# A change to a kernel

A Trainium2 kernel in raw Bass. Each change is traced through the code before it is run; then its result is given, and at the end why.

## The inputs

From the reference program:

~~~python
kernel_name = 'mk_conv_seq_d1_conv_nchw64_c0af1e'
_drawn_inputs = setup_inputs
def setup_inputs(seed: int = 0):
    np.random.seed(seed)
    _w = jnp.asarray
    def _rec_inputs():
        import jax
        import jax.numpy as jnp
        _gk = jax.random.key(seed)
        x = -0.000125 + 0.9999 * jax.random.normal(jax.random.fold_in(_gk, 1), (2, 64, 512, 512), jnp.float32)
        return x
    x = _rec_inputs()
    def _L0_conv_setup():
        import jax, jax.numpy as jnp
        import numpy as np
        from jax import lax
        _REC_LO = np.array([0.23037781330885523, 0.7148465705525415, 0.6308807679295904, -0.02798376941698385, -0.18703481171888114, 0.030841381835986965, 0.032883011666982945, -0.010597401784997278], dtype=np.float32)
        _DEC_LO = _REC_LO[::-1].copy()
        _DEC_HI = (_REC_LO * np.array([-1.0, 1.0] * 4, dtype=np.float32)).copy()
        _FLEN = 8
        _K = 0.1
        _LN_EPS = 1e-05
        def _dwt_last(x):
            pad = [(0, 0)] * (x.ndim - 1) + [(_FLEN - 1, _FLEN - 1)]
            xe = jnp.pad(x, pad, mode='symmetric')[..., 1:]
            L = xe.shape[-1]
            lhs = xe.reshape(-1, 1, L)
            rhs = jnp.stack([jnp.asarray(_DEC_LO[::-1]), jnp.asarray(_DEC_HI[::-1])])[:, None, :]
            y = lax.conv_general_dilated(lhs, rhs, window_strides=(2,), padding='VALID')
            y = y.reshape(x.shape[:-1] + (2, y.shape[-1]))
            return (y[..., 0, :], y[..., 1, :])
        def _dwt_axis(x, axis):
            x = jnp.swapaxes(x, axis, -1)
            a, d = _dwt_last(x)
            return (jnp.swapaxes(a, axis, -1), jnp.swapaxes(d, axis, -1))
        key = jax.random.key(seed)
        k1, k2, k3 = jax.random.split(key, 3)
        B, C, H, W = (2, 64, 512, 512)
        x = jax.random.normal(k1, (B, C, H, W), dtype=jnp.float32)
        conv_w = jax.random.normal(k2, (C, C), dtype=jnp.float32) * (1.0 / np.sqrt(C))
        conv_b = jax.random.normal(k3, (C,), dtype=jnp.float32) * 0.01
        ln_w = jnp.ones((C,), dtype=jnp.float32)
        ln_b = jnp.zeros((C,), dtype=jnp.float32)
        return {'x': x, 'conv_w': conv_w, 'conv_b': conv_b, 'ln_w': ln_w, 'ln_b': ln_b}
    _L0_conv_all = _L0_conv_setup()
    _L0_conv_in = {k: v for k, v in _L0_conv_all.items() if k in ('conv_w', 'conv_b', 'ln_w', 'ln_b', )}
    del _L0_conv_all
    return {
        "x": x,
        "L0_conv_conv_w": _L0_conv_in["conv_w"],
        "L0_conv_conv_b": _L0_conv_in["conv_b"],
        "L0_conv_ln_w": _L0_conv_in["ln_w"],
        "L0_conv_ln_b": _L0_conv_in["ln_b"],
    }
def setup_inputs(seed=0):
    import zlib
    import numpy as np
    out = dict(_drawn_inputs(seed))
    spreads = {'L0_conv_ln_w': (1.0, 0.2), 'L0_conv_ln_b': (0.0, 0.1)}
    factors = {'L0_conv_conv_b': 5.937}
    for name, (base, spread) in spreads.items():
        noise = np.random.default_rng([zlib.crc32(name.encode()), seed]).standard_normal(out[name].shape)
        drawn = base * np.exp(spread * noise) if base else spread * noise
        out[name] = jnp.asarray(drawn.astype(out[name].dtype))
    for name, factor in factors.items():
        out[name] = (out[name] * factor).astype(out[name].dtype)
    return out
~~~

## The kernel

This version passes the check below.

~~~python
from contextlib import ExitStack
import concourse.bass as bass
from concourse import mybir
import numpy as np
F32 = mybir.dt.float32
F32R = mybir.dt.float32r
ALU = mybir.AluOpType
ACT = mybir.ActivationFunctionType
AX = mybir.AxisListType
B, C, H, W = 2, 64, 512, 512
P = 128
NIMG = B * C
TAPS = 8
L = (H + TAPS - 1) // 2
NB = H // P
BW = P // 2 + 3
HALF = P + 3
LAP = 2 * HALF - L
K_GATE = 0.1
LN_EPS = 1e-5
GATE_ONE = 1.0 + 1e-8 / K_GATE ** 2
MB = 88
MSTART = [0, MB, 2 * HALF - MB]
MPAD = L + 2
SEG = [(0, 172), (172, 170), (342, 170)]
SEGLOW = [0, 86, L - MB]
PAIRS = L + 1
RG = 4
TPS = B * RG
STEPS = PAIRS // RG
TRIPS = STEPS // 2
WCOLS = 2 * RG
VB = 4
LOW = P // VB // 2
M_LAG = 3
Z_LAG = 5
LAG = TPS + 6
def filter_bands():
    lo = np.array([0.23037781330885523, 0.7148465705525415, 0.6308807679295904, -0.02798376941698385,
                   -0.18703481171888114, 0.030841381835986965, 0.032883011666982945,
                   -0.010597401784997278], dtype=np.float32)
    hi = (lo * np.array([-1.0, 1.0] * 4, dtype=np.float32))[::-1]
    full = np.zeros((2, L, H), np.float32)
    for f, taps in enumerate((lo, hi)):
        for n in range(L):
            for k in range(TAPS):
                i = 2 * n - (TAPS - 2) + k
                i = -1 - i if i < 0 else 2 * H - 1 - i if i >= H else i
                full[f, n, i] += taps[k]
    bands = np.zeros((P, NB, 2, BW), np.float32)
    for q in range(NB):
        bands[:, q] = full[:, q * BW - 3 * q:q * BW - 3 * q + BW, q * P:(q + 1) * P].transpose(2, 0, 1)
    return bands
def lerp(n):
    s = (n + 0.5) * L / H - 0.5
    i = int(np.floor(s))
    f = s - i
    return i, (0.0 if i < 0 else 1.0 if i + 1 >= L else 1.0 - f), (1.0 if i < 0 else 0.0 if i + 1 >= L else f)
def column_upsampler():
    up = np.zeros((MB, W), np.float32)
    for (w0, n), low in zip(SEG, SEGLOW):
        for w in range(w0, w0 + n):
            i, a, b = lerp(w)
            for k, v in ((i, a), (i + 1, b)):
                if v:
                    up[k - low, w] = v
    return up
def first_row(pair):
    return (8097 * pair - 2000) // 4096
def row_weights():
    f = np.zeros((2, C, PAIRS, 2), np.float32)
    seen = np.zeros(H, int)
    for pair in range(PAIRS):
        for g in range(2):
            h = tile_row(pair) + g
            i, a, b = lerp(h)
            if i + 1 == pair:
                seen[h] += 1
                f[0, :, pair, g], f[1, :, pair, g] = -a, -b
    assert (seen == 1).all()
    return f.reshape(P, 2 * PAIRS)
def tile_row(pair):
    return 0 if pair == 0 else H - 2 if pair == PAIRS - 1 else first_row(pair)
def selectors():
    p = np.arange(P)
    mean = np.zeros((P, TPS // VB, P // VB), np.float32)
    spread = np.zeros((P, TPS, P), np.float32)
    for v in range(TPS // VB):
        for at in (0, LOW):
            mean[p, v, at + 2 * v + p // C] = 1.0 / C
    for t in range(TPS):
        for at in (0, LOW):
            spread[at + P // VB * (t % VB) + 2 * (t // VB) + p // C, t, p] = 1.0
    minus_low = -(p % (P // VB) >= LOW).astype(np.float32)[:, None]
    return mean, spread, minus_low
def build(nc, x, conv_wt, conv_b, ln_w, ln_b, c_bands, c_up, c_rows, c_mean, c_spread, c_low, out):
    m_dram = nc.dram_tensor("m_scratch", (NIMG, MPAD, L), F32, kind="Internal").ap()
    x_img = x.rearrange("b c (q p) w -> (b c) p q w", p=P)
    x_rows_of = x.rearrange("b c h w -> b h c w")
    out_rows_of = out.rearrange("b c h w -> b h c w")
    with ExitStack() as ctx:
        def sb(name, shape, dt=F32):
            return ctx.enter_context(nc.sbuf_tensor(name, shape, dt))
        def sem(name):
            return ctx.enter_context(nc.semaphore(name))
        bands = sb("bands", [P, NB, 2, BW])
        up_in = sb("up_in", [MB, W])
        up_w = sb("up_w", [MB, W], F32R)
        rows_f = sb("rows_f", [P, 2 * PAIRS])
        mean_sel = sb("mean_sel", [P, TPS // VB, P // VB])
        spread_sel = sb("spread_sel", [P, TPS, P], F32R)
        minus_low = sb("minus_low", [P, 1])
        gate_one = sb("gate_one", [P, 1])
        ln_eps = sb("ln_eps", [P, 1])
        zero_row = sb("zero_row", [P, L])
        w_t = sb("w_t", [P, C])
        w_sum = sb("w_sum", [P, 1])
        w_cent = sb("w_cent", [P, C])
        b_rows = sb("b_rows", [P, C])
        b_sum = sb("b_sum", [P, 1])
        b_col = sb("b_col", [P, 1])
        b_cent = sb("b_cent", [P, 1])
        b_scaled = sb("b_scaled", [P, 1])
        lnw_col = sb("lnw_col", [P, 1])
        lnb_col = sb("lnb_col", [P, 1])
        rec = sb("rec", [MB, 2, 3, L])
        resid = sb("resid", [MB, 3, L])
        scaled = sb("scaled", [MB, 3, L])
        x_rows = sb("x_rows", [P, 2, B, RG // 2, 2, W])
        m_out = sb("m_out", [MB, 2, 3, L])
        m_rows = sb("m_rows", [P, 2, B, RG, L])
        w_rows = sb("w_rows", [P, 2, WCOLS, C])
        q_hi = sb("q_hi", [MB, 2, 3, P], F32R)
        q_lo = sb("q_lo", [MB, 2, 3, P], F32R)
        y_sq = sb("y_sq", [P, 2 * VB, W])
        y = sb("y", [P, 2, TPS, W])
        z = sb("z", [P, 2, TPS, W])
        def part(tensor, rows, at, shape):
            dims = [chr(ord("a") + i) for i in range(len(tensor.shape) - 1)]
            flat = tensor[:].rearrange(f"p {' '.join(dims)} -> p ({' '.join(dims)})")
            n = int(np.prod(shape))
            to = [chr(ord("a") + i) for i in range(len(shape))]
            ap = flat[0:rows, at:at + n].rearrange(f"p ({' '.join(to)}) -> p {' '.join(to)}",
                                                   **dict(zip(to[:-1], shape[:-1])))
            return ap, at + n
        x_in, _ = part(y, P, 0, (2, NB, W))
        hfilt, _ = part(x_rows, P, 2 * TPS * W - 2 * NB * 2 * 2 * HALF, (2, NB, 2, 2 * HALF))
        spread_in, _ = part(x_rows, P, 0, (TPS, P))
        sq, _ = part(y_sq, MB, 0, (3, 2, L))
        uv, at = part(z, MB, 0, (2, 3, 2, L))
        det, at = part(z, MB, at, (2, 3, L))
        energy, at = part(z, MB, at, (3, L))
        logd, _ = part(z, MB, at, (3, L))
        var = sb("var", [P, W])
        lvar = sb("lvar", [P, W])
        r_try = sb("r_try", [P, W])
        vr = sb("vr", [P, W])
        vrr = sb("vrr", [P, W])
        rstd = sb("rstd", [P, W])
        r_hi = sb("r_hi", [P, W], F32R)
        r_parts = sb("r_parts", [P, 2, W], F32R)
        banks = ctx.enter_context(nc.psum_tensor("banks", [P, 8, 512], F32))
        bands_in = sem("bands_in")
        const_in = sem("const_in")
        cleared = sem("cleared")
        pads_out = sem("pads_out")
        dve_chain = sem("dve_chain")
        ready = sem("ready")
        x_landed = [sem(f"x_landed{i}") for i in range(2)]
        m_stored = [sem(f"m_stored{i}") for i in range(2)]
        h_done = sem("h_done")
        h_act = sem("h_act")
        h_dve = sem("h_dve")
        folded = sem("folded")
        w_done = sem("w_done")
        uv_done = sem("uv_done")
        sq_done = sem("sq_done")
        det_done = sem("det_done")
        energy_done = sem("energy_done")
        log_done = sem("log_done")
        rec_done = sem("rec_done")
        resid_done = sem("resid_done")
        scaled_done = sem("scaled_done")
        m_done = sem("m_done")
        xr_landed = [[sem(f"xr_landed{i}{b}") for b in range(B)] for i in range(2)]
        mr_landed = [[sem(f"mr_landed{i}{b}") for b in range(B)] for i in range(2)]
        z_stored = [sem(f"z_stored{b}") for b in range(B)]
        wr_done = sem("wr_done")
        q_done = sem("q_done")
        qhi_done = sem("qhi_done")
        q_copied = sem("q_copied")
        y_done = sem("y_done")
        ysq_done = sem("ysq_done")
        y_copied = sem("y_copied")
        v_done = sem("v_done")
        var_done = sem("var_done")
        lvar_done = sem("lvar_done")
        rtry_done = sem("rtry_done")
        vr_done = sem("vr_done")
        vrr_done = sem("vrr_done")
        rstd_done = sem("rstd_done")
        rhi_done = sem("rhi_done")
        r_done = sem("r_done")
        bc_done = sem("bc_done")
        norm_done = sem("norm_done")
        relu_done = [sem(f"relu_done{b}") for b in range(B)]
        NCONST = 10
        WREADY = 1
        block = ctx.enter_context(nc.Block())
        def h_bank(col_block):
            pair = banks[:, 2 * (col_block % 2):2 * (col_block % 2) + 2, 0:2 * HALF]
            return pair.rearrange("p h (f n) -> p h f n", f=2)
        def w_bank(row_block):
            return banks[0:MB, 4 + 2 * (row_block % 2):6 + 2 * (row_block % 2), 0:L]
        def q_bank(t):
            return banks[0:MB, t % 2, 0:3 * P].rearrange("p (s m) -> p s m", s=3)
        def y_bank(t):
            return banks[:, 2 + t % 4, :]
        v_bank = banks[:, 6, :]
        def z_tile(k):
            return z[:, k // TPS % 2, k % TPS, :]
        bc_bank = banks[:, 7, :]
        @block.sync
        def _(sp):
            def load_image(i, u):
                sp.dma_start(x_in[:, u], x_img[i]).then_inc(x_landed[u], 16)
            sp.dma_start(bands[:], c_bands).then_inc(bands_in, 16)
            load_image(0, 0)
            for dst, src in ((up_in[:], c_up), (rows_f[:], c_rows),
                             (mean_sel[:], c_mean), (spread_in, c_spread), (minus_low[:], c_low)):
                sp.dma_start(dst, src).then_inc(const_in, 16)
            sp.dma_start(w_t[:], bass.AP(conv_wt.tensor, 0, [[0, 2], [C, C], [1, C]])).then_inc(const_in, 16)
            for col, src in ((b_col, conv_b), (lnw_col, ln_w), (lnb_col, ln_b)):
                sp.dma_start(col[:], bass.AP(src.tensor, 0, [[0, 2], [1, C], [1, 1]])).then_inc(const_in, 16)
            sp.dma_start(b_rows[:], bass.AP(conv_b.tensor, 0, [[0, P], [1, C]])).then_inc(const_in, 16)
            sp.wait_ge(cleared, 1)
            sp.dma_start(m_dram[:, 0, :], zero_row[:]).then_inc(pads_out, 16)
            sp.dma_start(m_dram[:, MPAD - 1, :], zero_row[:]).then_inc(pads_out, 16)
            load_image(1, 1)
            def store_m(i2, u):
                sp.wait_ge(m_done, 2 * i2 + u + 1)
                for k, at, rows, n in ((0, 0, MB, 0), (1, 0, P - MB, MB),
                                       (1, HALF - MB, L - MB - P, P), (2, 0, MB, L - MB)):
                    sp.dma_start(m_dram[2 * i2 + u, 1 + n:1 + n + rows, :],
                                 m_out[at:at + rows, u, k, :]).then_inc(m_stored[u], 16)
            def images(p, store=True):
                for u in range(2):
                    sp.wait_ge(h_done, 8 * p + NB * u - NB)
                    load_image(2 * p + u, u)
                    if store:
                        store_m(p - M_LAG, u)
            for p in range(1, M_LAG):
                images(p, store=False)
            with sp.Fori(M_LAG, NIMG // 2) as p:
                images(p)
            def load_x(step, u, t):
                b, r = t // RG, t % RG
                pair = RG * step + r
                low = tile_row(pair) if isinstance(step, int) else first_row(pair)
                if not (isinstance(step, int) and step < 2):
                    sp.wait_ge(y_done, TPS * step - 2 * TPS + t + 1)
                sp.dma_start(x_rows[r % 2 * C:(r % 2 + 1) * C, u, b, r // 2],
                             x[b, :, bass.ds(low, 2), :]).then_inc(xr_landed[u][b], 16)
            def load_m(step, u, b):
                if not (isinstance(step, int) and step < 2):
                    sp.wait_ge(q_done, TPS * step - 2 * TPS + RG * b + RG)
                for s in range(2):
                    src = m_dram[b * C:(b + 1) * C, bass.ds(RG * step + s, RG), :]
                    sp.dma_start(m_rows[s * C:(s + 1) * C, u, b], src).then_inc(mr_landed[u][b], 16)
            for t in range(RG):
                load_x(0, 0, t)
            sp.wait_ge(pads_out, 32)
            for u in range(2):
                sp.wait_ge(m_stored[u], 4 * 16 * (C // 2))
            for u in range(2):
                load_m(u, u, 0)
            for i2 in range(NIMG // 2 - M_LAG, NIMG // 2 - 1):
                for u in range(2):
                    store_m(i2, u)
            sp.wait_ge(w_done, 3 * (NIMG - 1))
            for t in range(RG, TPS):
                load_x(0, 0, t)
            sp.wait_ge(w_done, 3 * NIMG)
            for t in range(TPS):
                load_x(1, 1, t)
            for u in range(2):
                store_m(NIMG // 2 - 1, u)
            for u in range(2):
                sp.wait_ge(m_stored[u], 4 * 16 * (NIMG // 2))
            for u in range(2):
                load_m(u, u, 1)
            def step(n, u):
                for t in range(TPS):
                    if t % RG == 0:
                        load_m(n, u, t // RG)
                    load_x(n, u, t)
            for n in range(2, 6):
                step(n, n % 2)
            with sp.Fori(3, TRIPS) as p:
                for u in range(2):
                    step(2 * p + u, u)
            step(STEPS - 1, 0)
        @block.gpsimd
        def _(pool):
            def store_z(step, u, j):
                b, r = j % B, j // B
                t = RG * b + r
                pool.wait_ge(relu_done[b], 16 * RG * step + 16 * (r + 1))
                if not (isinstance(step, int) and step == 0 and r == 0):
                    pool.wait_ge(z_stored[b], 32 * RG * step + 32 * r)
                low, halves = first_row(RG * step + r), (0, 1)
                if isinstance(step, int):
                    low = tile_row(RG * step + r)
                    if RG * step + r == PAIRS - 1:
                        halves = (1,)
                for g in halves:
                    pool.dma_start(out[b, :, bass.ds(low + g, 1), :].rearrange("c h w -> c (h w)"),
                                   z[g * C:(g + 1) * C, u, t, :]).then_inc(z_stored[b], 32 // len(halves))
            def step(n, u):
                for j in range(TPS):
                    store_z(n, u, j)
            step(0, 0)
            step(1, 1)
            with pool.Fori(1, TRIPS) as p:
                for u in range(2):
                    step(2 * p + u, u)
            step(STEPS - 1, 0)
            for b in range(B):
                pool.wait_ge(z_stored[b], 32 * PAIRS)
        @block.tensor
        def _(pe):
            def h_filters(i2, u, first=False):
                pe.wait_ge(x_landed[u], 16 * i2 + 16)
                for q in range(NB):
                    if not (first and q < 2):
                        done = 8 * i2 + NB * u + q - 1
                        pe.wait_ge(h_act, done)
                        pe.wait_ge(h_dve, done)
                    o = h_bank(q)
                    for k in range(NB):
                        n = 64 * (k % 2)
                        last = nc.tensor.matmul(o[:, k // 2, :, n:n + BW], x_in[:, u, k, q * P:(q + 1) * P],
                                                bands[:, k], start=(k % 2 == 0), stop=(k % 2 == 1),
                                                skip_group_check=True)
                    last.then_inc(h_done, 1)
            def w_filters(i2, u, first=False):
                pe.wait_ge(folded, 2 * i2 + u + 1)
                for k in range(3):
                    if not (first and k < 2):
                        done = 6 * i2 + 3 * u + k - 1
                        pe.wait_ge(uv_done, done)
                    o = w_bank(3 * u + k)
                    for f in range(2):
                        for q in range(NB):
                            last = nc.tensor.matmul(o[:, f, 64 * q:64 * q + BW],
                                                    hfilt[:, u, q, 1 - f, MSTART[k]:MSTART[k] + MB],
                                                    bands[:, q, f, :], start=(q == 0), stop=(q == NB - 1),
                                                    skip_group_check=True)
                    last.then_inc(w_done, 1)
            pe.wait_ge(bands_in, 16)
            h_filters(0, 0, first=True)
            h_filters(0, 1)
            w_filters(0, 0, first=True)
            h_filters(1, 0)
            w_filters(0, 1)
            with pe.Fori(1, NIMG // 2 - 1) as p:
                h_filters(p, 1)
                w_filters(p, 0)
                h_filters(p + 1, 0)
                w_filters(p, 1)
            h_filters(NIMG // 2 - 1, 1)
            w_filters(NIMG // 2 - 1, 0)
            w_filters(NIMG // 2 - 1, 1)
            def conv_m(p, k):
                p, k = p + k // (2 * TPS), k % (2 * TPS)
                u, b, r = k // TPS, k % TPS // RG, k % RG
                if r == 0:
                    pe.wait_ge(mr_landed[u][b], 2 * 16 * p + 2 * 16)
                if k % TPS == 0:
                    pe.wait_ge(wr_done, 2 * p + u + 1)
                if not (isinstance(p, int) and p == 0 and k < 2):
                    pe.wait_ge(q_copied, 2 * TPS * p + k - 1)
                for s in range(3):
                    last = nc.tensor.matmul(q_bank(k)[:, s, :], m_rows[:, u, b, r, SEGLOW[s]:SEGLOW[s] + MB],
                                            w_rows[:, u, 2 * r:2 * r + 2, :].rearrange("p g c -> p (g c)"),
                                            start=True, stop=True)
                last.then_inc(q_done, 1)
            def conv_x_ready(p, k):
                u, b, r = k // TPS, k % TPS // RG, k % RG
                if r == 0:
                    pe.wait_ge(xr_landed[u][b], 16 * RG * p + 16 * RG)
                if not (isinstance(p, int) and p == 0 and k < 4):
                    pe.wait_ge(y_copied, 2 * TPS * p + k - 2)
            def conv_x(k):
                u, b, r = k // TPS, k % TPS // RG, k % RG
                for g in range(2):
                    for t in range(2):
                        rows = slice(t * C, (t + 1) * C)
                        nc.tensor.matmul(y_bank(k + t)[g * C:(g + 1) * C, :], w_cent[rows, :],
                                         x_rows[rows, u, b, r // 2, g, :],
                                         start=True, stop=False, skip_group_check=True)
            def up(p, k):
                o = y_bank(k)
                pe.wait_ge(q_copied, 2 * TPS * p + k + 1)
                for s, (w0, n) in enumerate(SEG):
                    for part in (q_hi, q_lo):
                        last = nc.tensor.matmul(o[:, w0:w0 + n], part[:, k % 2, s, :], up_w[:, w0:w0 + n],
                                                start=False, stop=(s == 2 and part is q_lo), skip_group_check=True)
                last.then_inc(y_done, 1)
            def variances(p, k):
                u, v = (k % (2 * TPS)) // TPS, k % TPS // VB
                pe.wait_ge(ysq_done, 2 * TPS * p + k + VB)
                if v == 0 and not (isinstance(p, int) and p == 0 and k < TPS):
                    pe.wait_ge(var_done, 2 * p + k // TPS)
                for t in range(VB):
                    rows = slice(P // VB * t, P // VB * (t + 1))
                    last = nc.tensor.matmul(v_bank[rows, :], mean_sel[:, v, :], y_sq[:, (k + t) % (2 * VB), :],
                                            start=(v == 0), stop=(v == TPS // VB - 1))
                last.then_inc(v_done, 1)
            def spread(p, k, first=False):
                u, t = (k % (2 * TPS)) // TPS, k % TPS
                if t == 0:
                    pe.wait_ge(r_done, 2 * p + k // TPS + 1)
                if not (first and k < 1):
                    pe.wait_ge(norm_done, 2 * TPS * p + k)
                nc.tensor.matmul(bc_bank, spread_sel[:, t, :], r_parts[:, u, :],
                                 start=True, stop=True).then_inc(bc_done, 1)
            def trip(p, first=False, last=False):
                tiles = TPS if last else 2 * TPS
                for k in range(tiles):
                    if k % VB == 2 and not (first and k == 2):
                        variances(p, k - 2 - VB)
                    if k % 2 == 0:
                        conv_x_ready(p, k)
                    if not (last and k == tiles - 1):
                        conv_m(p, k + 1)
                    if k % 2 == 0:
                        conv_x(k)
                    if not (first and k < LAG):
                        spread(p, k - LAG, first)
                    up(p, k)
            pe.wait_ge(ready, WREADY)
            for bank_user in (h_act, h_dve):
                pe.wait_ge(bank_user, NB * NIMG)
            pe.wait_ge(uv_done, 3 * NIMG)
            conv_m(0, 0)
            trip(0, first=True)
            with pe.Fori(1, TRIPS) as p:
                trip(p)
            trip(TRIPS, last=True)
            variances(TRIPS, TPS - VB)
            for k in range(TPS - LAG, TPS):
                spread(TRIPS, k)
        @block.scalar
        def _(act):
            nc.scalar.preload_act_table_set("natural_log_exp_and_others")
            act.wait_ge(cleared, 1)
            def copy_h(i2, u, q):
                act.wait_ge(h_done, 8 * i2 + NB * u + q + 1)
                if q == 0 and not (isinstance(i2, int) and i2 == 0):
                    act.wait_ge(w_done, 6 * i2 + 3 * u - 3)
                nc.scalar.copy(hfilt[:, u, q, :, 0:HALF], h_bank(q)[:, 0]).then_inc(h_act, 1)
            def copy_uv(i2, u, k):
                act.wait_ge(w_done, 6 * i2 + 3 * u + k + 1)
                if k == 0 and not (isinstance(i2, int) and i2 == 0):
                    act.wait_ge(det_done, 2 * i2 + u - 1)
                    act.wait_ge(sq_done, 2 * i2 + u - 1)
                nc.scalar.copy(uv[:, u, k], w_bank(3 * u + k)).then_inc(uv_done, 1)
            def squares(i2, u):
                act.wait_ge(uv_done, 6 * i2 + 3 * u + 3)
                if not (isinstance(i2, int) and i2 == 0 and u == 0):
                    act.wait_ge(energy_done, 2 * i2 + u)
                nc.scalar.activation(sq, uv[:, u], ACT.Square, scale=1.0 / K_GATE).then_inc(sq_done, 1)
            def log(i2, u):
                act.wait_ge(energy_done, 2 * i2 + u + 1)
                if not (isinstance(i2, int) and i2 == 0 and u == 0):
                    act.wait_ge(rec_done, 2 * i2 + u)
                nc.scalar.activation(logd, energy, ACT.Ln, bias=gate_one[0:MB, :]).then_inc(log_done, 1)
            def exp(i2, u):
                act.wait_ge(log_done, 2 * i2 + u + 1)
                if not (isinstance(i2, int) and i2 == 0):
                    act.wait_ge(m_done, 2 * i2 + u - 1)
                nc.scalar.activation(rec[:, u], logd, ACT.Exp, scale=-1.0).then_inc(rec_done, 1)
            def step(i2, u, before=True, after=True):
                n2, b2, v = i2 + u, i2 - 1 + u, 1 - u
                for q in range(NB):
                    if after:
                        copy_h(n2, v, q)
                    if before and q == 1:
                        squares(b2, v)
                for k in range(3):
                    copy_uv(i2, u, k)
                    if before and k == 0:
                        log(b2, v)
                    if before and k == 1:
                        exp(b2, v)
            for q in range(NB):
                copy_h(0, 0, q)
            step(0, 0, before=False)
            step(0, 1)
            step(1, 0)
            step(1, 1)
            with act.Fori(2, NIMG // 2 - 1) as p:
                step(p, 0)
                step(p, 1)
            step(NIMG // 2 - 1, 0)
            step(NIMG // 2 - 1, 1, after=False)
            squares(NIMG // 2 - 1, 1)
            log(NIMG // 2 - 1, 1)
            exp(NIMG // 2 - 1, 1)
            def copy_q(p, k):
                act.wait_ge(q_done, 2 * TPS * p + k + 1)
                if not (isinstance(p, int) and p == 0 and k < 2):
                    act.wait_ge(y_done, 2 * TPS * p + k - 1)
                nc.scalar.copy(q_hi[:, k % 2], q_bank(k)).then_inc(qhi_done, 1)
            def square_y(p, k):
                act.wait_ge(y_done, 2 * TPS * p + k + 1)
                if k % VB == 0 and not (isinstance(p, int) and p == 0 and k < 2 * VB):
                    act.wait_ge(v_done, 2 * TPS // VB * p + k // VB - 1)
                nc.scalar.activation(y_sq[:, k % (2 * VB), :], y_bank(k), ACT.Square, bias=b_cent[:]
                                     ).then_inc(ysq_done, 1)
                if not (isinstance(p, int) and p == 0):
                    act.wait_ge(norm_done, 2 * TPS * p + k - 2 * TPS + 1)
                nc.scalar.activation(y[:, k // TPS, k % TPS, :], y_bank(k), ACT.Identity, scale=lnw_col[:],
                                     bias=b_scaled[:]).then_inc(y_copied, 1)
            def first_rsqrt(n, u, first):
                act.wait_ge(v_done, TPS // VB * n + TPS // VB)
                if not first:
                    act.wait_ge(rstd_done, n)
                nc.scalar.activation(lvar[:], v_bank, ACT.Ln, bias=ln_eps[:]).then_inc(lvar_done, 1)
                act.wait_ge(lvar_done, n + 1)
                nc.scalar.activation(r_try[:], lvar[:], ACT.Exp, scale=-0.5).then_inc(rtry_done, 1)
            def trip(p, first=False, last=False):
                tiles = TPS if last else 2 * TPS
                for k in range(tiles):
                    if not (last and k == tiles - 1):
                        copy_q(p, k + 1)
                    if k % TPS == 2 and not (first and k == 2):
                        first_rsqrt(2 * p + k // TPS - 1, 1 - k // TPS, first)
                    if k >= 1:
                        square_y(p, k - 1)
                    elif not first:
                        square_y(p - 1, 2 * TPS - 1)
            act.wait_ge(ready, WREADY)
            copy_q(0, 0)
            trip(0, first=True)
            with act.Fori(1, TRIPS) as p:
                trip(p)
            trip(TRIPS, last=True)
            square_y(TRIPS, TPS - 1)
            first_rsqrt(STEPS - 1, 0, False)
        @block.vector
        def _(dve):
            nc.vector.memset(gate_one[:], GATE_ONE)
            nc.vector.memset(ln_eps[:], LN_EPS)
            nc.vector.memset(zero_row[:], 0.0).then_inc(cleared, 1)
            def copy_h(i2, u, q):
                dve.wait_ge(h_done, 8 * i2 + NB * u + q + 1)
                if q == 0 and not (isinstance(i2, int) and i2 == 0):
                    dve.wait_ge(w_done, 6 * i2 + 3 * u - 3)
                nc.vector.tensor_copy(hfilt[:, u, q, :, HALF:2 * HALF], h_bank(q)[:, 1]).then_inc(h_dve, 1)
            def fold(i2, u):
                dve.wait_ge(h_act, 8 * i2 + NB * u + NB)
                dve.wait_ge(h_dve, 8 * i2 + NB * u + NB)
                both = hfilt[:, u, :, :, HALF:HALF + LAP]
                nc.vector.tensor_tensor(both, both, hfilt[:, u, :, :, HALF - LAP:HALF], ALU.add).then_inc(folded, 1)
            def detail(i2, u):
                dve.wait_ge(uv_done, 6 * i2 + 3 * u + 3)
                if not (isinstance(i2, int) and i2 == 0):
                    dve.wait_ge(scaled_done, 2 * i2 + u - 1)
                nc.vector.tensor_tensor(det[:, u], uv[:, u, :, 0, :], uv[:, u, :, 1, :], ALU.add).then_inc(det_done, 1)
            def energies(i2, u):
                dve.wait_ge(sq_done, 2 * i2 + u + 1)
                if not (isinstance(i2, int) and i2 == 0 and u == 0):
                    dve.wait_ge(resid_done, 2 * i2 + u)
                nc.vector.tensor_tensor(energy, sq[:, :, 0, :], sq[:, :, 1, :], ALU.add).then_inc(energy_done, 1)
            def gate(i2, u, part):
                n = 2 * i2 + u + 1
                if part == 0:
                    dve.wait_ge(rec_done, n)
                    nc.vector.scalar_tensor_tensor(resid[:], energy, GATE_ONE, rec[:, u],
                                                   ALU.add, ALU.mult).then_inc(resid_done, 1)
                if part == 1:
                    dve.wait_ge(resid_done, n)
                    dve.wait_ge(det_done, n)
                    nc.vector.scalar_tensor_tensor(scaled[:], resid[:], -2.0, det[:, u],
                                                   ALU.add, ALU.mult).then_inc(scaled_done, 1)
                if part == 2:
                    dve.wait_ge(scaled_done, n)
                    if not (isinstance(i2, int) and i2 == 0):
                        dve.wait_ge(m_stored[u], 4 * 16 * i2)
                    nc.vector.tensor_tensor(m_out[:, u], scaled[:], rec[:, u], ALU.mult).then_inc(m_done, 1)
            def step(i2, u, before=True, after=True):
                n2, b2, v = i2 + u, i2 - 1 + u, 1 - u
                two_before = not (isinstance(i2, int) and i2 == 0)
                for q in range(NB):
                    if after:
                        copy_h(n2, v, q)
                    if two_before and q == 1:
                        gate(i2 - 1, u, 0)
                    if before and q == 2:
                        energies(b2, v)
                if after:
                    fold(n2, v)
                if before:
                    detail(b2, v)
                if two_before:
                    gate(i2 - 1, u, 1)
                    gate(i2 - 1, u, 2)
            for q in range(NB):
                copy_h(0, 0, q)
            fold(0, 0)
            dve.wait_ge(const_in, 16 * NCONST)
            nc.vector.tensor_copy(spread_sel[:], spread_in)
            nc.vector.tensor_copy(up_w[:], up_in[:])
            nc.vector.reduce_sum(w_sum[:], w_t[:], AX.X)
            nc.vector.reduce_sum(b_sum[:], b_rows[:], AX.X).then_inc(dve_chain, 1)
            dve.wait_ge(dve_chain, 1)
            nc.vector.scalar_tensor_tensor(w_cent[:], w_sum[:].to_broadcast([P, C]), -1.0 / C, w_t[:],
                                           ALU.mult, ALU.add)
            nc.vector.scalar_tensor_tensor(b_cent[:], b_sum[:], -1.0 / C, b_col[:], ALU.mult, ALU.add
                                           ).then_inc(dve_chain, 1)
            dve.wait_ge(dve_chain, 2)
            nc.vector.tensor_tensor(b_scaled[:], b_cent[:], lnw_col[:], ALU.mult).then_inc(ready, 1)
            step(0, 0, before=False)
            step(0, 1)
            step(1, 0)
            step(1, 1)
            with dve.Fori(2, NIMG // 2 - 1) as p:
                step(p, 0)
                step(p, 1)
            step(NIMG // 2 - 1, 0)
            step(NIMG // 2 - 1, 1, after=False)
            for part in range(3):
                gate(NIMG // 2 - 1, 0, part)
            energies(NIMG // 2 - 1, 1)
            detail(NIMG // 2 - 1, 1)
            for part in range(3):
                gate(NIMG // 2 - 1, 1, part)
            def row_weights_of(p, u, first=False):
                if not first:
                    dve.wait_ge(q_done, 2 * TPS * p + TPS * u - TPS)
                f = rows_f[:, bass.ds((2 * p + u) * WCOLS, WCOLS)]
                nc.vector.tensor_tensor(w_rows[:, u], f.unsqueeze(2).to_broadcast([P, WCOLS, C]),
                                        w_cent[:].unsqueeze(1).to_broadcast([P, WCOLS, C]),
                                        ALU.mult).then_inc(wr_done, 1)
            def relu(p, k):
                dve.wait_ge(norm_done, 2 * TPS * p + k + 1)
                zt = z_tile(k)
                nc.vector.tensor_scalar(zt, zt, lnb_col[:], 0.0, ALU.add, ALU.max
                                        ).then_inc(relu_done[k % TPS // RG], 16)
            def split_q(p, k):
                dve.wait_ge(qhi_done, 2 * TPS * p + k + 1)
                if not (isinstance(p, int) and p == 0 and k < 2):
                    dve.wait_ge(y_done, 2 * TPS * p + k - 1)
                nc.vector.tensor_tensor(q_lo[:, k % 2], q_bank(k), q_hi[:, k % 2].bitcast(F32),
                                        ALU.subtract).then_inc(q_copied, 1)
            def read_variance(n, u, first):
                dve.wait_ge(lvar_done, n + 1)
                if not first:
                    dve.wait_ge(vr_done, n)
                nc.vector.tensor_scalar(var[:], v_bank, LN_EPS, None, ALU.add).then_inc(var_done, 1)
            def newton(n, part):
                if part == 0:
                    dve.wait_ge(rtry_done, n + 1)
                    dve.wait_ge(var_done, n + 1)
                    nc.vector.tensor_tensor(vr[:], var[:], r_try[:], ALU.mult).then_inc(vr_done, 1)
                if part == 1:
                    dve.wait_ge(vr_done, n + 1)
                    nc.vector.scalar_tensor_tensor(vrr[:], vr[:], -0.5, r_try[:],
                                                   ALU.mult, ALU.mult).then_inc(vrr_done, 1)
                if part == 2:
                    dve.wait_ge(vrr_done, n + 1)
                    nc.vector.scalar_tensor_tensor(rstd[:], vrr[:], 1.5, r_try[:],
                                                   ALU.add, ALU.mult).then_inc(rstd_done, 1)
            def split_r(n, u, part):
                if part == 0:
                    dve.wait_ge(rstd_done, n + 1)
                    if not (isinstance(n, int) and n == 0):
                        dve.wait_ge(r_done, n)
                    nc.vector.tensor_copy(r_hi[:], rstd[:]).then_inc(rhi_done, 1)
                if part == 1:
                    dve.wait_ge(rhi_done, n + 1)
                    if not (isinstance(n, int) and n < 2):
                        dve.wait_ge(bc_done, TPS * (n - 1))
                    nc.vector.scalar_tensor_tensor(r_parts[:, u, :], r_hi[:].bitcast(F32), minus_low[:], rstd[:],
                                                   ALU.mult, ALU.add).then_inc(r_done, 1)
            def normalise(p, k):
                k2, step = k % (2 * TPS), 2 * p + k // TPS
                dve.wait_ge(bc_done, 2 * TPS * p + k + 1)
                dve.wait_ge(y_copied, 2 * TPS * p + k + 1)
                if not (isinstance(step, int) and step < 2):
                    dve.wait_ge(z_stored[k2 % TPS // RG], 32 * RG * step + 32 * (k2 % RG + 1) - 32 * 2 * RG)
                nc.vector.tensor_tensor(z_tile(k), bc_bank, y[:, k2 // TPS, k2 % TPS, :], ALU.mult).then_inc(norm_done, 1)
            def trip(p, first=False, last=False):
                tiles = TPS if last else 2 * TPS
                for k in range(tiles):
                    u, at = k // TPS, k % TPS
                    n = 2 * p + u - 1
                    stats = not (first and k < TPS)
                    if not (last and k == tiles - 1):
                        split_q(p, k + 1)
                    if stats and at == 2:
                        read_variance(n, 1 - u, first)
                    if stats and at == 4:
                        split_r(n, 1 - u, 0)
                    if k >= LAG:
                        normalise(p, k - LAG)
                    elif not first:
                        normalise(p - 1, k - LAG + 2 * TPS)
                    if stats and at == 2:
                        newton(n, 0)
                        newton(n, 1)
                    if stats and at == 3:
                        newton(n, 2)
                    if stats and at == 4:
                        split_r(n, 1 - u, 1)
                    if at == 1 and not last:
                        row_weights_of(p + u, 1 - u, first and u == 0)
                    if k >= LAG:
                        relu(p, k - LAG)
                    elif not first:
                        relu(p - 1, k - LAG + 2 * TPS)
            row_weights_of(0, 0, first=True)
            split_q(0, 0)
            trip(0, first=True)
            trip(1)
            with dve.Fori(2, TRIPS) as p:
                trip(p)
            trip(TRIPS, last=True)
            read_variance(STEPS - 1, 0, False)
            for part in range(3):
                newton(STEPS - 1, part)
            for part in range(2):
                split_r(STEPS - 1, 0, part)
            for k in range(TPS - LAG, TPS):
                normalise(TRIPS, k)
                relu(TRIPS, k)
_INS = ['x', 'L0_conv_conv_w', 'L0_conv_conv_b', 'L0_conv_ln_w', 'L0_conv_ln_b']
_OUTS = [((B, C, H, W), 'float32')]
def kernel(**inputs):
    import numpy as _np
    import concourse.bacc as _bacc
    from concourse import mybir as _mybir
    from concourse.bass_utils import run_bass_kernel_spmd as _run
    nc = _bacc.Bacc("TRN2", target_bir_lowering=False, num_devices=1)
    arrays, args = {}, []
    given = [(name, inputs[name]) for name in _INS]
    given[1] = ("conv_w_transposed", _np.asarray(given[1][1]).T)
    mean, spread, minus_low = selectors()
    given += [("bands", filter_bands()), ("up", column_upsampler()), ("rows", row_weights()),
              ("mean", mean), ("spread", spread), ("minus_low", minus_low)]
    for name, a in given:
        a = _np.ascontiguousarray(a)
        arrays[f"in_{name}_dram"] = a
        args.append(nc.dram_tensor(f"in_{name}_dram", a.shape, _mybir.dt.from_np(a.dtype), kind="ExternalInput").ap())
    for i, (shape, dtype) in enumerate(_OUTS):
        dt = _mybir.dt.from_np(_np.dtype(dtype))
        args.append(nc.dram_tensor(f"out_{i}_dram", shape, dt, kind="ExternalOutput").ap())
    build(nc, *args)
    r = _run(nc, [arrays], core_ids=[0])
    got = tuple(r.results[0][f"out_{i}_dram"] for i in range(len(_OUTS)))
    return got[0]
~~~

## The check

Each version is built for the chip and then run in the instruction-level simulator with its race detector on. The run must end, and the outputs must be finite and agree with the reference within bounds. A version can fail by a data race, a semaphore race, a deadlock, NaN or inf, wrong values, a read of memory that it has not written, or a refusal by the build. The simulator fills memory that was never written with NaN and refuses most reads of bytes that still belong to an earlier tile. The race detector takes semaphore waits and drains, with what follows from them, as order. Queue order serves between TensorE's matmuls and transposes, except in the row-tile case below; on another engine it does not order a compute instruction's write after an earlier compute instruction's read, whatever the distance. It also counts as data races, when nothing orders them, two engines on one PSUM bank and 32-partition quadrant, reads included; two matmuls from different row tiles of one tiling mode into one bank and quadrant; and two Pool instructions in which different Q7 cores both read or both write the same 16 partitions, the cores being counted from each operand's start partition. A wait on an engine's compute instruction covers its earlier compute instructions. Most reads of SBUF or PSUM bytes last written under another tensor's name are refused, padding included.

## Change 1, to the kernel above

~~~diff
--- before.py
+++ after.py
@@ -184,7 +184,7 @@
         m_done = sem("m_done")
         xr_landed = [[sem(f"xr_landed{i}{b}") for b in range(B)] for i in range(2)]
         mr_landed = [[sem(f"mr_landed{i}{b}") for b in range(B)] for i in range(2)]
-        z_stored = [sem(f"z_stored{b}") for b in range(B)]
+        z_stored = [[[sem(f"z_stored{g}{b}{i}") for i in range(2)] for b in range(B)] for g in range(2)]
         wr_done = sem("wr_done")
         q_done = sem("q_done")
         qhi_done = sem("qhi_done")
@@ -302,20 +302,24 @@
             step(STEPS - 1, 0)
         @block.gpsimd
         def _(pool):
+            def stored_before(g, b, step, r):
+                if not (isinstance(step, int) and RG * step + r < 0):
+                    pool.wait_ge(z_stored[g][b][r % 2], 16 * (RG // 2) * step + 16 * (r // 2) + 16)
+            def store_row(g, b, step, r, u):
+                pair = RG * step + r
+                low = tile_row(pair) if isinstance(pair, int) else first_row(pair)
+                t = RG * b + r % RG
+                pool.dma_start(out[b, :, bass.ds(low + g, 1), :].rearrange("c h w -> c (h w)"),
+                               z[g * C:(g + 1) * C, u if r >= 0 else 1 - u, t, :]
+                               ).then_inc(z_stored[g][b][r % 2], 16)
             def store_z(step, u, j):
                 b, r = j % B, j // B
-                t = RG * b + r
+                if not (isinstance(step, int) and step == 0 and r == 0):
+                    stored_before(1, b, step, r - 2)
+                    stored_before(0, b, step, r - 3)
+                    store_row(0, b, step, r - 1, u)
                 pool.wait_ge(relu_done[b], 16 * RG * step + 16 * (r + 1))
-                if not (isinstance(step, int) and step == 0 and r == 0):
-                    pool.wait_ge(z_stored[b], 32 * RG * step + 32 * r)
-                low, halves = first_row(RG * step + r), (0, 1)
-                if isinstance(step, int):
-                    low = tile_row(RG * step + r)
-                    if RG * step + r == PAIRS - 1:
-                        halves = (1,)
-                for g in halves:
-                    pool.dma_start(out[b, :, bass.ds(low + g, 1), :].rearrange("c h w -> c (h w)"),
-                                   z[g * C:(g + 1) * C, u, t, :]).then_inc(z_stored[b], 32 // len(halves))
+                store_row(1, b, step, r, u)
             def step(n, u):
                 for j in range(TPS):
                     store_z(n, u, j)
@@ -326,7 +330,9 @@
                     step(2 * p + u, u)
             step(STEPS - 1, 0)
             for b in range(B):
-                pool.wait_ge(z_stored[b], 32 * PAIRS)
+                for i in range(2):
+                    pool.wait_ge(z_stored[0][b][i], 16 * ((PAIRS - i) // 2))
+                    pool.wait_ge(z_stored[1][b][i], 16 * (PAIRS // 2))
         @block.tensor
         def _(pe):
             def h_filters(i2, u, first=False):
@@ -690,7 +696,10 @@
                 dve.wait_ge(bc_done, 2 * TPS * p + k + 1)
                 dve.wait_ge(y_copied, 2 * TPS * p + k + 1)
                 if not (isinstance(step, int) and step < 2):
-                    dve.wait_ge(z_stored[k2 % TPS // RG], 32 * RG * step + 32 * (k2 % RG + 1) - 32 * 2 * RG)
+                    r = k2 % RG
+                    for g in range(2):
+                        dve.wait_ge(z_stored[g][k2 % TPS // RG][r % 2],
+                                    16 * (RG // 2) * step + 16 * (r // 2 + 1) - 16 * RG)
                 nc.vector.tensor_tensor(z_tile(k), bc_bank, y[:, k2 // TPS, k2 % TPS, :], ALU.mult).then_inc(norm_done, 1)
             def trip(p, first=False, last=False):
                 tiles = TPS if last else 2 * TPS
~~~

### Trace

1. Hunks in order.
 - Semaphores: `z_stored[b]` (2) becomes `z_stored[g][b][i]` (8), indexed by row half, batch and pair parity.
 - Pool stores: `stored_before` and `store_row` are new. At pair r the queue now stores half g=0 of pair r-1, then half g=1 of pair r. The special case for the last pair is gone. Buffers are `z` and DRAM `out`.
 - Pool tail waits: four per batch.
 - `normalise` on VectorE: one wait becomes two, one per half.

2. Constants: L = 519//2 = 259, PAIRS = 260, STEPS = 65, TRIPS = 32, RG = 4, TPS = 8. Pool runs steps 0 and 1 as Python ints, steps 2..63 in `pool.Fori(1, TRIPS)`, then step 64. The semaphore total comes to roughly 60, against the 256 on the core, of which some are reserved. The names `z_stored{g}{b}{i}` are distinct.

3. Which rows does each pair write? Pair 0 has rows 0,1. `first_row(1)` = 6097//4096 = 1, giving rows 1,2. `first_row(2)` = 14194//4096 = 3. The last ones are `first_row(257)` = 507, `first_row(258)` = 2087026//4096 = 509, and pair 259 at 510. The increment of `first_row` is 1 or 2, so the only possible overlap is g=1 of pair q with g=0 of pair q+1. The owner is the pair with `i + 1 == pair`: row 1 has s = 0.259, i = 0, so pair 1 owns it. In general `first_row(pair)` is the first row a pair owns, so g=0 of q+1 must land after g=1 of q.

4. Is that order kept? Completion of Pool DMAs is not given by the queue; the Trainium skill's DMA page says only the full completion increment orders them. Before `store_row(0, b, step, r - 1, u)` the code runs `stored_before(1, b, step, r - 2)`. With q+1 = r-1, that is g=1 of q. At step 0, r=2: g=0 of pair 1 (row 1) follows a wait for `z_stored[1][b][0]` >= 0+0+16, which is g=1 of pair 0. The junk row 1 of pair 0 lands first, and the right one covers it.

5. Counts in `stored_before`: 32*step + 16*(r//2) + 16.
 - r=-2: parity 0, r//2 = -1, so 32*step. Even pairs through 4*step-2 number 2*step; equal.
 - r=-1 (argument): parity 1, also 32*step, and odd pairs through 4*step-1 number 2*step.
 - r=-3: parity 1, r//2 = -2, so 32*step-16. Odd pairs through 4*step-3 number 2*step-1; equal.
 - r=0 and r=1: 32*step+16, one more on each parity; equal.
 At step 1, r=0: g=1 parity 0 >= 32 (pairs 0 and 2) and g=0 parity 1 >= 16 (pair 1). Both are already issued. At step 0 the negative pairs are skipped by `RG * step + r < 0`, since nothing precedes them.

6. Can two DMAs in flight share one semaphore, so that a partial count mixes? Half 0: the store of pair r-1 follows `stored_before(0, b, step, r - 3)`, the previous pair of the same parity. Half 1: the store of pair r follows `stored_before(1, b, step, r - 2)`, again the same parity. One DMA at most is outstanding per semaphore, so every multiple of 16 names one DMA.

7. Which slot of `z` does the delayed half read? `u if r >= 0 else 1 - u`, with t = 4b + r%4. At step 1 (u=1), r=-1: slot 0, t=4b+3, pair 3: the tile of step 0. At step 2 (u=0): slot 1, pair 7, step 1. At step 64 (u=0): slot 1, pair 255, step 63. All name the producing slot. In the loop `pair` is not an int, so `first_row(pair)` is taken; the smallest is 7, hence positive and not an edge pair. As ints, pair 0 takes `tile_row` 0 and pair 259 takes 510.

8. Is the delayed half read after its relu? At pair r-1 the same queue executed `pool.wait_ge(relu_done[b], 16 * RG * step + 16 * (r + 1))` for that pair and batch; its later DMA comes behind a wait already met. For the g=1 store the wait sits directly before it.

9. Does VectorE overwrite `z` too soon? `normalise` writes 128 partitions, thus both halves. Its wait is 32*step + 16*(r//2+1) - 64 for each g. At step 2, r=0: 16, pair 0 stored, both halves. At step 2, r=3: parity 1, 64+32-64 = 32, pairs 1 and 3. At step 63, r=2: 2016+32-64 = 1984 = 16*124, even pairs 0..246 number 124, and 4*61+2 = 246. In the tail `normalise(TRIPS, -6)`: k2 = 10, step 63, b = 0, r = 2, consistent. Steps 0 and 1 have no earlier contents to store.

10. Could the delay close a cycle? Pool visits b0r0, b1r0, b0r1 and so on. Half 0 of step s, b0, r3 goes out at step s+1, j=0, before the wait on that pair's relu. Half 0 of step s, b1, r3 goes out at j=1 of step s+1, after the relu of step s+1, b0, r0 is waited for. VectorE needs them only for step s+2 (tiles 3 and 7). The relu of step s+1 needs only stores of step s-1, whose last half is issued at j=1 of step s. The dependence always runs backward. The last reuse of a slot is step 64, needing step 62, whose delayed halves are issued in step 63.

11. The end: at step 64, r=3, g=0 of pair 258 (row 509) and g=1 of pair 259 (row 511) are stored; g=0 of pair 259 is never stored. Row 510 comes from g=1 of pair 258; s(510) = 257.74, so i+1 = 258 is its owner. Row 511 belongs to pair 259. Tail waits for g=0: 130 evens (0..258) against (260-0)//2 = 130; 129 odds (1..257) against 259//2 = 129. For g=1: 130 on each parity. All are met exactly, none exceeds the issued total. Row 0 comes from g=0 of pair 0, stored at step 0, r=1.

12. Remaining write pairs in `out`: g=1 of r against g=0 of r-1 are rows low(r)+1 and low(r-1), distinct as low rises. Same halves never coincide. Operands are the same 64-partition slices as before. The added expression is a negative constant on a loop value; how the builder lowers it is not visible, but waits with subtracted constants appear elsewhere.

13. Weighing: no fault was found. The riskiest access is the delayed g=0 write over the junk row of the preceding pair, closed by `stored_before(1, b, step, r - 2)`; the delayed read of `z` is closed by the two-half wait in `normalise`. The forecast is that the version passes.

Verdict before the run: it passes the check (chance of passing: 93 in 100).

### Result

The version passed the check. It also gave the right result on a Trainium2 chip.

## Why change 1 passed

A near version failed with a semaphore race:

~~~text
SemaphoreRace: Pool (I-594) waits for semaphore $134 z_stored10 >= 16, which can be met by Pool (I-582) (incremented it to 16) and also by Pool (I-592) (incremented it to 48): on hardware the wait may pass after either.
~~~

From that version to this one (the hunks that bear on the fault; one other is left out):

~~~diff
--- before.py
+++ after.py
@@ -185,5 +185,5 @@
         xr_landed = [[sem(f"xr_landed{i}{b}") for b in range(B)] for i in range(2)]
         mr_landed = [[sem(f"mr_landed{i}{b}") for b in range(B)] for i in range(2)]
-        z_stored = [[sem(f"z_stored{g}{b}") for b in range(B)] for g in range(2)]
+        z_stored = [[[sem(f"z_stored{g}{b}{i}") for i in range(2)] for b in range(B)] for g in range(2)]
         wr_done = sem("wr_done")
         q_done = sem("q_done")
@@ -303,17 +303,22 @@
         @block.gpsimd
         def _(pool):
-            def store_row(g, pair, b, u, t):
+            def stored_before(g, b, step, r):
+                if not (isinstance(step, int) and RG * step + r < 0):
+                    pool.wait_ge(z_stored[g][b][r % 2], 16 * (RG // 2) * step + 16 * (r // 2) + 16)
+            def store_row(g, b, step, r, u):
+                pair = RG * step + r
                 low = tile_row(pair) if isinstance(pair, int) else first_row(pair)
+                t = RG * b + r % RG
                 pool.dma_start(out[b, :, bass.ds(low + g, 1), :].rearrange("c h w -> c (h w)"),
-                               z[g * C:(g + 1) * C, u, t, :]).then_inc(z_stored[g][b], 16)
+                               z[g * C:(g + 1) * C, u if r >= 0 else 1 - u, t, :]
+                               ).then_inc(z_stored[g][b][r % 2], 16)
             def store_z(step, u, j):
                 b, r = j % B, j // B
-                t, pair = RG * b + r, RG * step + r
-                pool.wait_ge(relu_done[b], 16 * pair + 16)
-                store_row(1, pair, b, u, t)
-                if not (isinstance(pair, int) and pair == 0):
-                    if not (isinstance(pair, int) and pair == 1):
-                        pool.wait_ge(z_stored[1][b], 16 * pair - 16)
-                    store_row(0, pair - 1, b, u if r else 1 - u, t - 1 if r else t + RG - 1)
+                if not (isinstance(step, int) and step == 0 and r == 0):
+                    stored_before(1, b, step, r - 2)
+                    stored_before(0, b, step, r - 3)
+                    store_row(0, b, step, r - 1, u)
+                pool.wait_ge(relu_done[b], 16 * RG * step + 16 * (r + 1))
+                store_row(1, b, step, r, u)
             def step(n, u):
                 for j in range(TPS):
@@ -691,6 +697,8 @@
                 dve.wait_ge(y_copied, 2 * TPS * p + k + 1)
                 if not (isinstance(step, int) and step < 2):
-                    for stored in z_stored:
-                        dve.wait_ge(stored[k2 % TPS // RG], 16 * RG * step + 16 * (k2 % RG + 1) - 16 * 2 * RG)
+                    r = k2 % RG
+                    for g in range(2):
+                        dve.wait_ge(z_stored[g][k2 % TPS // RG][r % 2],
+                                    16 * (RG // 2) * step + 16 * (r // 2 + 1) - 16 * RG)
                 nc.vector.tensor_tensor(z_tile(k), bc_bank, y[:, k2 // TPS, k2 % TPS, :], ALU.mult).then_inc(norm_done, 1)
             def trip(p, first=False, last=False):
~~~

Rule, from the Trainium skill's DMA page: two DMAs in flight on one semaphore can fill each other's count, so a wait for a multiple of 16 can pass before the earlier one has landed. The message applies the same rule.

The delicate spot is `out`. g=1 of pair 0 writes row 1, which pair 1 owns, and g=0 of pair 1 must land after it. In the near version `z_stored[1][b]` took every pair's g=1 store, and the store of pair 2 was issued before the wait `16 * pair - 16`, here 16. The stores of pairs 0, 1 and 2 could all be in flight. That is the message: `z_stored10 >= 16`, met by the increment to 16 and also by the one to 48. Passing early, g=0 of pair 1 could land before pair 0's stale row 1 (not run on a chip).

Here `stored_before(1, b, step, r - 2)` and `stored_before(0, b, step, r - 3)` come ahead of both stores, and each parity has its own semaphore. Pair r's g=1 store is issued only after pair r-2's has landed, and the same holds for g=0. Each semaphore therefore has one DMA outstanding, and a count of 16 on parity 0 names pair 0 alone. The first of those waits also orders the overlapping row. The two-half wait in `normalise` uses the same split counts, 32*step + 16*(r//2 + 1) - 64, which name pair 4*(step-2)+r exactly.

The trace in hindsight. The forecast was right. Steps 4, 5 and 6 decided it: the row-1 overlap is ordered by `stored_before(1, b, step, r - 2)`, the counts match the stores issued, and each semaphore has one DMA outstanding. Recounted: 32*step for argument r=-2 or -1, 32*step-16 for r=-3; at step 63, r=2 the wait is 1984 = 16*124; tail counts are 130 and 129 for g=0, 130 and 130 for g=1; 60 semaphores in all. The lowering of the negative constant, left open in step 12, is settled by the build and the passing run. The chip run gave the right result.

To carry over. When a change splits or delays DMA stores that count on a semaphore, list which stores can be in flight on it at each wait, and check that each store the wait does not count is ordered after that wait or after the stores it counts. Then check that overlapping DRAM rows are ordered by such a wait.
